# A change to a kernel

A Trainium2 kernel in raw Bass for eight cores. Each change is traced through the code before it is run; then its result is given, and at the end why.

## The inputs

The reference program's inputs, by name, type and shape, before any split over the cores:

~~~text
L0_attn_x: float32 [4, 2048, 2048]
L0_attn_w_qkv: float32 [2048, 6144]
L0_attn_w_g: float32 [2048, 2048]
L0_attn_w_proj: float32 [2048, 2048]
L0_attn_gn_weight: float32 [2048]
L0_attn_gn_bias: float32 [2048]
L0_ffn_simple_bias: float32 [2048]
L0_ffn_w_down: float32 [32, 2048]
L0_ffn_w_up: float32 [2048, 32]
L0_ffn_w_router: float32 [3, 2048]
L0_ffn_ln1_scale: float32 [2048]
L0_ffn_ln1_bias: float32 [2048]
L0_ffn_wq: float32 [2048, 2048]
L0_ffn_wk: float32 [2048, 2048]
L0_ffn_wv: float32 [2048, 2048]
L0_ffn_wo: float32 [2048, 2048]
L0_ffn_ln2_scale: float32 [2048]
L0_ffn_ln2_bias: float32 [2048]
L0_ffn_w_ff1: float32 [8192, 2048]
L0_ffn_w_ff2: float32 [2048, 8192]
~~~

## The kernel

This version passes the check below. Parts that the changes do not touch are left out, as marked.

~~~python
import numpy as np
import ml_dtypes
from contextlib import ExitStack
import concourse.bass as bass
import concourse.mybir as mybir
from concourse import bacc
from concourse.bass_utils import run_bass_kernel_spmd
F32 = mybir.dt.float32
BF16 = mybir.dt.bfloat16
I32 = mybir.dt.int32
U32 = mybir.dt.uint32
AF = mybir.ActivationFunctionType
ALU = mybir.AluOpType
AX = mybir.AxisListType
P = 128
BFDT = ml_dtypes.bfloat16
C = 2048
CT = 16
H = 16
EPS = 1e-5
SKIP = 1.0e6
LOG_EXP = "natural_log_exp_and_others"
U_RV, U_RKT, U_PJ, U_FV = 0, 16, 32, 48
U_RK, U_RQ, U_G, U_FQ, U_FK, U_WO = 64, 80, 96, 112, 128, 144
U_F1, U_F2, U_WD, U_N = 160, 224, 288, 289
# ... lines 26 to 30 left out
B_SEL = B_A0 + 17
def chunks(total, w=512):
    return [(o, min(w, total - o)) for o in range(0, total, w)]
class Role:
    def __init__(self, left, own, parts):
        self.L, self.OT = left, own
# ... lines 37 to 44 left out
        self.NR = len(parts)
# ... lines 46 to 49 left out
    def plan(self):
        self.plan_s0()
        self.plan_pieces()
        self.plan_ffn()
        self.plan_units()
    def plan_s0(self):
        L, TT = self.L, self.TT
        it = []
        def v(p, t):
            it.append(("V", p, t))
            if 1 <= t <= L:
                it.append(("S", p, t - 1))
# ... lines 62 to 95 left out
        def put(at, *x):
            extra.setdefault(min(at, len(gates) - 1), []).extend(x)
# ... lines 98 to 129 left out
    def plan_ffn(self):
# ... lines 131 to 162 left out
        for h in range(H):
            big = [x for x in ph[h + 1] if x[0] in ("FK", "FV")]
            T = 4 * len(big)
# ... lines 166 to 172 left out
    def plan_units(self):
        L, TT = self.L, self.TT
        un, self.umap = [], {}
        slot_of = {}
        def add(key, src, slot, rel):
            self.umap[key] = len(un)
            un.append((src, slot, rel))
# ... lines 180 to 198 left out
        for ct in range(CT):
# ... lines 200 to 214 left out
        def fv(g):
            for q in range(4):
                add(("FV", g, q), U_FV + g * 4 + q, vs[q], ("fp", self.fidx[("FV", g, TT - 1)]))
        def fk(h):
            add(("FK", h), U_FK + h, kk[h % 4], ("fp", self.fidx[("FK", h, len(self.all_ch) - 1)]))
# ... lines 220 to 229 left out
        for ct in range(CT):
            add(("WO", ct), U_WO + ct, s[k % 8], ("wo", (ct, self.NR - 1)))
            k += 1
        for q in range(4):
            for i in range(16):
                add(("F1", q * 16 + i), U_F1 + q * 16 + i, s[k % 8], ("f1", (q * 16 + i, self.NR - 1)))
                k += 1
            for ct in range(CT):
                add(("F2", q, ct), U_F2 + q * 16 + ct, s[k % 8], ("f2", (q, ct, self.NR - 1)))
                k += 1
        self.units = un
        def after(m):
            u = max(self.umap[x[:2]] for x in self.pieces[:m + 1] if x[0] in ("K", "Q", "G"))
            return u + 8
        ex = {}
        ex.setdefault(after(self.pidx[("R1",)]), []).append(("wup",))
        for st in range(self.OT):
            m = self.pidx[("R2", self.range_of[st])]
            if st >= 2:
                m = max(m, self.pidx[("TS", st - 2, 1)])
            ex.setdefault(after(m), []).append(("slot", st))
        self.rows = [(k, st) for st in range(self.OT) for k in ("x0", "s", "x1")]
        u = self.umap[("FK", 2)]
        for i, x in enumerate(self.rows):
            ex.setdefault(u + i // 2, []).append(("row",) + x)
        self.extra = ex
        GS = 4 * self.NR
        self.back = {}
        for g in range(3):
            for j in range(1, GS):
                a, e = (j - 1) * self.OT // (GS - 1), j * self.OT // (GS - 1)
                i = (g + 1) * GS + j
                self.back[(i // self.NR, i % self.NR)] = [(g, st) for st in range(a, e)]
        f1 = [(f, r) for r in range(self.NR) for f in range(4)]
        f1 += [(f, r) for f in range(4, 16) for r in range(self.NR)]
        self.ff = [("F1", f, r) for f, r in f1]
        for q in range(4):
            if q:
                self.ff += [("F1", f, r) for f in range(q * 16, q * 16 + 16) for r in range(self.NR)]
            for ct in range(CT):
                self.ff += [("F2", q, ct, r) for r in range(self.NR)]
        self.ffidx = {x: n for n, x in enumerate(self.ff)}
ROLES = [Role(0, 10, [4, 3, 3]), Role(10, 6, [3, 3])]
class Count:
    def __init__(self):
        self.full, self.known = False, {}
        self.now = {}
    def up(self, sem, key, n=1):
        self.now[sem] = self.now.get(sem, 0) + n
        self.known[sem, key] = self.now[sem]
        return n
    def at(self, sem, key):
        return self.known[sem, key] if self.full else 1
class Sems:
    def __init__(self, nc, es):
        self.nc, self.es, self.have = nc, es, {}
    def __getitem__(self, name):
        if name not in self.have:
            self.have[name] = self.es.enter_context(self.nc.semaphore("s_" + name))
        return self.have[name]
class Mem:
    def __init__(self, nc, tag):
        self.nc, self.tag, self.top = nc, tag, 16512
        self.peak = 0
    def new(self, name, shape, dtype):
        n = 1
        for s in shape[1:]:
            n *= s
        b = n * (2 if dtype == BF16 else 4)
        b = (b + 31) // 32 * 32
        t = self.nc.alloc_sbuf_tensor_at(self.tag + name, list(shape), dtype, offset=self.top)
        self.top += b
        self.peak = max(self.peak, self.top)
        assert self.top <= 229344, (name, self.top)
        return t
class Bufs:
    def __init__(self, nc, r, tag, ps):
        m = Mem(nc, tag)
        L, OT, TT, OWN, TK = r.L, r.OT, r.TT, r.OWN, r.TK
# ... lines 309 to 337 left out
        self.ring = [m.new(f"ring{i}", [P, C], BF16) for i in range(8)]
# ... lines 339 to 418 left out
        W = max(w for _, _, _, w in r.ranges)
# ... lines 420 to 431 left out
        if L:
            assert m.top <= z2
            m.top = z3d
            self.vg = [m.new(f"vg{i}", [P, TT, 512], BF16) for i in range(2)]
# ... lines 436 to 441 left out
            self.sts = m.new("sts", [P, C], BF16)
        m.top = x0
        self.x2 = m.new("x2", [P, CT, OWN], F32)
        assert m.top <= z2
        m.top = z2
        self.x2n = m.new("x2n", [P, CT, OWN], BF16)
        m.top = z3
        self.h = m.new("h", [P, 16, OWN], BF16)
        m.top = z3 + 4 * OWN * 2
        self.xr = [m.new(f"xr{i}", [P, OWN], BF16) for i in range(3)]
        self.xc = [m.new(f"xc{i}", [P, W], BF16) for i in range(3)]
        self.xq = [m.new(f"xq{i}", [P, W], BF16) for i in range(3)]
        ztb = m.top
        self.ta = [m.new(f"ta{i}", [P, 2, W], F32) for i in range(2)]
        self.ms = m.new("ms", [P, OWN], F32)
        self.rv = m.new("rv", [P, OWN], F32)
        m.top = z3 + 4 * OWN * 2
        self.tb = [m.new(f"tb{i}", [P, 2, W], BF16) for i in range(2)]
        assert m.top <= ztb
        m.top = z2
        self.sgb = m.new("sgb", [P, 4, OWN], BF16)
        self.xo = [m.new("xo0", [P, OT, 512], F32)]
        self.sv = m.new("sv", [P, OT, 512], BF16)
        assert m.top <= z3
        m.top = x0
        self.xo += [m.new(f"xo{g}", [P, OT, 512], F32) for g in range(1, 4)]
        self.peak = m.peak
class Body:
    def __init__(self, r, b, d, s, c):
        self.r, self.b, self.d, self.s, self.c = r, b, d, s, c
    def slot(self, key):
        return self.r.units[self.r.umap[key]][1]
    def wsem(self, key):
        return "w%d" % self.slot(key)
    def fvec(self, k, ct):
        return self.b.cf[:, F_VEC + k * CT + ct:F_VEC + k * CT + ct + 1]
    def fcol(self, k):
        return self.b.cf[:, k:k + 1]
    def bf(self, bank):
        return self.b.ps[bank][:].bitcast(BF16)
    def freed(self, m):
        kind = self.r.pieces[m][0]
        if kind in ("K", "Q"):
            return "pfd", m
        if kind in ("G", "MK", "RR", "PB", "PR"):
            return "pfa", m
        if kind == "TS":
            return ("tsa" if self.r.pieces[m][2] == 0 else "tsd"), m
        return "pfx", m
    def pe_s0(self, pe):
# ... lines 492 to 495 left out
        for x in r.s0:
            kind, t = x[0], x[-1]
            if kind == "T":
                pe.wait_ge(s["xn"], c.at("xn", t))
                if t:
                    pe.wait_ge(s["ta"], c.at("ta", t - 1))
                for k in range(8):
                    i = pe.transpose(self.bf(6)[:, k * P:(k + 1) * P],
                                     b.xt[t % r.NX][:, k * P:(k + 1) * P], eye)
                i.then_inc(s["tp"], c.up("tp", (t, 0)))
                if t:
                    pe.wait_ge(s["td"], c.at("td", t - 1))
                for k in range(8):
                    i = pe.transpose(self.bf(7)[:, k * P:(k + 1) * P],
                                     b.xt[t % r.NX][:, (k + 8) * P:(k + 9) * P], eye)
                i.then_inc(s["tp"], c.up("tp", (t, 1)))
                continue
            p = x[1]
# ... lines 514 to 527 left out
            if t == 0:
                for q in range(4):
                    w = (name, p, q)
                    pe.wait_ge(s[self.wsem(w)], c.at(self.wsem(w), w))
            pe.wait_ge(s["ta"], c.at("ta", t))
            pe.wait_ge(s["td"], c.at("td", t))
            if n >= 4:
# ... lines 535 to 541 left out
    def act_s0(self, act):
# ... lines 543 to 545 left out
        for t in range(r.TT):
# ... lines 547 to 552 left out
            if t:
                act.wait_ge(s["tp"], c.at("tp", (t - 1, 0)))
                act.activation(b.xn[:, 0:8, (t - 1) * P:t * P],
                               self.bf(6).rearrange("p (a n) -> p a n", n=P),
                               AF.Copy).then_inc(s["ta"], c.up("ta", t - 1))
            act.wait_ge(s["nm"], c.at("nm", t))
            act.wait_ge(s["rs"], c.at("rs", t))
            if t >= r.NX:
                act.wait_ge(s["tp"], c.at("tp", (t - r.NX, 1)))
                if t - r.NX >= r.L:
                    row = "row%d" % (t % r.NX)
# ... lines 564 to 566 left out
        t = r.TT
        act.wait_ge(s["tp"], c.at("tp", (t - 1, 0)))
        act.activation(b.xn[:, 0:8, (t - 1) * P:t * P],
                       self.bf(6).rearrange("p (a n) -> p a n", n=P),
                       AF.Copy).then_inc(s["ta"], c.up("ta", t - 1))
        act.wait_ge(s["rp0"], c.at("rp0", 2))
        act.activation(b.rp[:], b.lv[:], AF.Ln, bias=self.fcol(F_EPS1),
# ... lines 574 to 620 left out
    def dve_router(self, dve, k):
        r, b, s, c = self.r, self.b, self.s, self.c
        o, j = divmod(k, 2)
        x = (r.TT + o) % 3
        dve.wait_ge(s["x%d" % x], c.at("x%d" % x, ("r", o)))
        dve.wait_ge(s["dve"], c.at("dve", ("wd", j)))
        dve.scalar_tensor_tensor(b.w0[:], b.xb[x][:], b.mv[:, r.L + o, 0:1], b.wr[:, j, :],
                                 op0=ALU.subtract, op1=ALU.mult,
                                 accum_out=b.dl[:, j, o:o + 1]).then_inc(s["rt"], c.up("rt", k))
    def dve_s0(self, dve):
# ... lines 631 to 636 left out
        def stats(t):
            dve.wait_ge(s["x%d" % (t % 3)], c.at("x%d" % (t % 3), t))
            if t:
                dve.wait_ge(s["mv"], c.at("mv", t - 1))
            for k in range(4):
                i = dve.bn_stats(b.bn[:, k, :], b.xb[t % 3][:, k * 512:(k + 1) * 512])
            i.then_inc(s["dve"], c.up("dve", ("bn", t)))
            dve.wait_ge(s["dve"], c.at("dve", ("bn", t)))
            dve.bn_aggr(b.mv[:, t, :], b.bn[:]).then_inc(s["mv"], c.up("mv", t))
        def shift(t):
            dve.wait_ge(s["rs"], c.at("rs", t))
            dve.tensor_scalar(b.nm[:, t:t + 1], b.mv[:, t, 0:1], b.rs[:, t:t + 1], -1.0,
                              op0=ALU.mult, op1=ALU.mult).then_inc(s["nm"], c.up("nm", t))
# ... lines 650 to 652 left out
        for x in seq[:nt]:
            if x[0] == "T":
                t = x[1]
                dve.wait_ge(s["tp"], c.at("tp", (t, 1)))
                dve.tensor_copy(b.xn[:, 8:16, t * P:(t + 1) * P],
                                self.bf(7).rearrange("p (a n) -> p a n", n=P)
# ... lines 659 to 669 left out
        while n < len(r.groups):
            self.dve_group(dve, n)
            n += 1
            if n == first + 2:
                for j in range(2):
                    dve.wait_ge(s["wr"], c.at("wr", 2))
                    dve.tensor_tensor(b.wr[:, j, :], b.w0[:], b.wr[:, j, :],
                                      op=ALU.subtract).then_inc(s["dve"], c.up("dve", ("wd", j)))
            if n > first + 2 and k < 2 * r.OT:
                self.dve_router(dve, k)
# ... lines 680 to 685 left out
        ta, tb, tc = b.mt[:, 0, :], b.mt[:, 1, :], b.mt[:, 2, :]
        dve.wait_ge(s["rt"], c.at("rt", 2 * r.OT - 1))
        dve.tensor_scalar(ta, d1, 0.0, None, op0=ALU.is_ge).then_inc(s["dve"], c.up("dve", ("dm", 0)))
        dve.tensor_scalar(tb, d2, 0.0, None, op0=ALU.is_ge).then_inc(s["dve"], c.up("dve", ("dm", 1)))
        dve.tensor_tensor(tc, d2, d1, op=ALU.is_ge).then_inc(s["dve"], c.up("dve", ("dm", 2)))
        dve.wait_ge(s["dve"], c.at("dve", ("dm", 2)))
        dve.tensor_tensor(m0, ta, tb, op=ALU.mult).then_inc(s["dve"], c.up("dve", ("dm", 3)))
        dve.wait_ge(s["dve"], c.at("dve", ("dm", 3)))
        dve.tensor_tensor(ta, m0, tc, op=ALU.mult).then_inc(s["dve"], c.up("dve", ("dm", 4)))
        dve.wait_ge(s["dve"], c.at("dve", ("dm", 4)))
        dve.tensor_tensor(m1, tc, ta, op=ALU.subtract).then_inc(s["dve"], c.up("dve", ("dm", 5)))
        dve.wait_ge(s["dve"], c.at("dve", ("dm", 5)))
        dve.tensor_tensor(tb, m0, m1, op=ALU.add).then_inc(s["dve"], c.up("dve", ("dm", 6)))
        dve.wait_ge(s["dve"], c.at("dve", ("dm", 6)))
        dve.tensor_scalar(m2, tb, -1.0, 1.0, op0=ALU.mult, op1=ALU.add).then_inc(s["dve"], c.up("dve", ("dm", 7)))
        dve.wait_ge(s["dve"], c.at("dve", ("dm", 7)))
        dve.tensor_copy(b.m2[:, 0, 0:r.OT], m2).then_inc(s["dve"], c.up("dve", ("dm", 8)))
        k = 9
        for (t0, nt, _, _) in r.ranges:
# ... lines 705 to 712 left out
        for i, (t0, nt, _, _) in enumerate(r.ranges):
# ... lines 714 to 721 left out
        dve.wait_ge(s["cst"], c.at("cst", 1))
        dve.tensor_copy(c6[:, 0:r.OT, 3:4], rp.unsqueeze(2)).then_inc(s["dve"], c.up("dve", ("d6", 0)))
        dve.wait_ge(s["dve"], c.at("dve", ("d6", 0)))
        dve.tensor_tensor(b.mt[:, 1, :].unsqueeze(2), rp.unsqueeze(2), c6[:, 0:r.OT, 3:4],
                          op=ALU.subtract).then_inc(s["dve"], c.up("dve", ("d6", 1)))
        dve.wait_ge(s["dve"], c.at("dve", ("d6", 1)))
        dve.tensor_copy(c6[:, 0:r.OT, 4:5], b.mt[:, 1, :].unsqueeze(2)).then_inc(s["dve"], c.up("dve", ("d6", 2)))
        dve.wait_ge(s["dve"], c.at("dve", ("d6", 2)))
        dve.tensor_tensor(c6[:, 0:r.OT, 5:6], b.mt[:, 1, :].unsqueeze(2), c6[:, 0:r.OT, 4:5],
                          op=ALU.subtract).then_inc(s["dve"], c.up("dve", ("d6", 3)))
    def sp_s0(self, sp):
        r, b, d, s, c = self.r, self.b, self.d, self.s, self.c
# ... lines 734 to 739 left out
        def left_table(k):
            if k >= len(r.kgroups):
                return
            _, p, t = r.kgroups[k]
            if k >= 3:
                sp.wait_ge(s["ge"], c.at("ge", r.gidx[r.kgroups[k - 3]]))
            sp.dma_start(out=b.tk[k % 3][:], in_=d["tabk"][p, t]
                         ).then_inc(s["tk%d" % (k % 3)], c.up("tk%d" % (k % 3), k, 16))
# ... lines 748 to 755 left out
        for t in range(r.TT):
# ... lines 757 to 772 left out
            if r.L and t and nk < r.L:
                left_table(nk)
                nk += 1
        sp.wait_ge(s["tp"], c.at("tp", (r.TT - 1, 1)))
        for t in range(r.TT - r.NX, r.TT):
            sp.wait_ge(s["row%d" % (t % r.NX)], c.at("row%d" % (t % r.NX), t))
# ... lines 779 to 1053 left out
    def dve_bias(self, dve):
        b, s, c = self.b, self.s, self.c
        dve.wait_ge(s["sbr"], c.at("sbr", 1))
        dve.wait_ge(s["wup"], c.at("wup", 0))
        dve.tensor_copy(b.wup[32:33, :], b.stg[32:33, :]).then_inc(s["dve"], c.up("dve", ("ws", 0)))
        dve.tensor_copy(b.wup[64:65, :], b.stg[64:65, :]).then_inc(s["dve"], c.up("dve", ("ws", 1)))
        dve.wait_ge(s["dve"], c.at("dve", ("ws", 1)))
        dve.tensor_tensor(b.wup[64:65, :], b.stg[64:65, :], b.wup[64:65, :],
                          op=ALU.subtract).then_inc(s["dve"], c.up("dve", ("ws", 2)))
    def dve_ahead(self, dve, m):
        r, b, s, c = self.r, self.b, self.s, self.c
        kind, i = r.pieces[m][0], r.pieces[m][-1]
        if kind in ("PB", "PR", "RR"):
# ... lines 1067 to 1074 left out
            if last:
                dve.wait_ge(s["pc"], c.at("pc", last[-1]))
            for k in range(nt):
                dve.tensor_scalar(b.dg[k][:], b.cf[:, F_EYE:F_EYE + P], col[:, t0 + k:t0 + k + 1],
                                  None, op0=ALU.mult).then_inc(s["dg"], c.up("dg", (m, k)))
        elif kind == "R2":
            t0, nt, _, w = r.ranges[i]
# ... lines 1082 to 1106 left out
        c0, cw = r.own_ch[ch]
# ... lines 1108 to 1126 left out
        t0, nt, _, w = r.ranges[k]
# ... lines 1128 to 1134 left out
        def col(i):
            return b.sb6[:, 0:nt, i:i + 1]
        def to(t):
            return t[:, t0:t0 + nt].unsqueeze(2)
# ... lines 1139 to 1180 left out
    def sp_slots(self, sp):
        r, b, d, s, c = self.r, self.b, self.d, self.s, self.c
        m = r.pidx[("TS", r.OT - 1, 0)]
        sp.wait_ge(s["tsa"], c.at("tsa", m))
        sp.wait_ge(s["tsd"], c.at("tsd", m + 1))
        for k in range(4):
            sp.dma_start(out=d["xs"][:, k * 4 * r.OWN:(k + 1) * 4 * r.OWN].rearrange(
                "p (a n) -> p a n", n=r.OWN), in_=b.xs[:, k * 4:k * 4 + 4, :]
            ).then_inc(s["xsd"], c.up("xsd", k, 16))
# ... lines 1190 to 1222 left out
    def act_s3(self, act):
        r, b, s, c = self.r, self.b, self.s, self.c
        N = 4 * r.OT
# ... lines 1226 to 1240 left out
    def dve_s3(self, dve):
        r, b, s, c = self.r, self.b, self.s, self.c
        N = 4 * r.OT
# ... lines 1244 to 1262 left out
    def norm_steps(self):
        r = self.r
        st = [("s", ct, 0, r.OWN) for ct in range(CT)]
        return st + [("t", ct, c0, cw) for ct in range(CT) for c0, cw in r.all_ch]
    def norm_due(self, n):
        r = self.r
        each = 4 * len(r.all_ch)
        p, t = divmod(n, r.OT)
        if p == 0:
            return CT * (t + 1) // r.OT
        if p < 4:
            return CT + (p - 1) * each + each * (t + 1) // r.OT
        return CT + 3 * each + min(each, (n - 4 * r.OT + 2) // 2)
    def dve_norm(self, dve, k, x):
        r, b, s, c = self.r, self.b, self.s, self.c
        kind, ct, c0, cw = x
# ... lines 1279 to 1286 left out
        dve.scalar_tensor_tensor(t, t, self.fvec(LN1S, ct), sc, op0=ALU.mult, op1=ALU.mult
                                 ).then_inc(s["dn"], c.up("dn", k))
    def act_norm(self, act, k, x):
        b, s, c = self.b, self.s, self.c
        kind, ct, c0, cw = x
        t = b.xs[:, ct, :] if kind == "s" else b.xn[:, ct, c0:c0 + cw]
        act.wait_ge(s["dn"], c.at("dn", k))
        act.activation(t, t, AF.Identity, bias=self.fvec(LN1B, ct)).then_inc(s["an"], c.up("an", k))
    def sp_s3(self, sp):
        r, b, d, s, c = self.r, self.b, self.d, self.s, self.c
        N = 4 * r.OT
        def load(n):
            p, t = divmod(n, r.OT)
            x = n % 3
            if n >= 3:
                sp.wait_ge(s["yd"], c.at("yd", n - 3))
            sp.dma_start(out=b.xp[x][:], in_=d["x_all"][(r.L + t) * P:(r.L + t + 1) * P,
                                                       p * 512:(p + 1) * 512]
                         ).then_inc(s["xl%d" % x], c.up("xl%d" % x, n, 16))
# ... lines 1306 to 1318 left out
    def width(self, ap, k):
        return ap.shape_from_register(self.regs[k])
    def pe_regs(self, pe):
        r, b, s, c = self.r, self.b, self.s, self.c
        pe.wait_ge(s["dve"], c.at("dve", ("nr", 0)))
        self.regs = []
        for k in range(r.NR):
            val = pe.value_load(b.nreg[0:1, k:k + 1], min_val=1, max_val=r.ranges[k][3])
            reg = pe.shape_register(k)
            pe.move_shape([reg], [[(1, val)]])
            self.regs.append(reg)
# ... lines 1330 to 1350 left out
    def pe_qnorm(self, pe, n):
        r, b, s, c = self.r, self.b, self.s, self.c
        h, k = divmod(n, r.NR)
        cw = r.ranges[k][3]
        if n == 0:
            pe.wait_ge(s["pz"], c.at("pz", ("q", r.NR - 1)))
        pe.wait_ge(s["q2"], c.at("q2", n))
        pe.matmul(self.width(b.ps[2 + k][:, 0:cw], k), b.cb[:, B_SEL + 15 - h:B_SEL + 143 - h],
                  self.width(b.q2[n % 2][:, 0:cw], k), start=(h == 0), stop=(h == H - 1)
                  ).then_inc(s["qn"], c.up("qn", n))
    def act_q(self, act):
        r, b, s, c = self.r, self.b, self.s, self.c
        for n in range(H * r.NR):
            h, k = divmod(n, r.NR)
            _, _, c0, cw = r.ranges[k]
            act.wait_ge(s["fq"], c.at("fq", n))
            act.activation(b.q[:, h, c0:c0 + cw], b.ps[5 + n % 3][:, 0:cw], AF.Copy,
                           scale=float(P) ** -0.5).then_inc(s["qe"], c.up("qe", n))
            for i in range(self.norm_due(4 * r.OT + n - 1), self.norm_due(4 * r.OT + n)):
                self.act_norm(act, i, self.norm_steps()[i])
# ... lines 1371 to 1385 left out
    def pe_s4(self, pe):
# ... lines 1387 to 1393 left out
        for m, x in enumerate(r.fpieces):
# ... lines 1395 to 1423 left out
            else:
                h, ch = x[1], x[2]
                cw = r.all_ch[ch][1]
                pe.wait_ge(s["k2"], c.at("k2", r.fidx[("FK", h, ch)]))
                pe.matmul(ps[:, 0:cw], ones, b.k2[(h * nk + ch) % 2][:, 0:cw], start=True,
                          stop=True).then_inc(s["fp"], c.up("fp", m))
# ... lines 1430 to 1433 left out
    def rows_landed(self, e):
        s, c = self.s, self.c
        N = 4 * self.r.OT
        for x in range(3):
            n = max(q for q in range(N) if q % 3 == x)
            e.wait_ge(s["so%d" % x], c.at("so%d" % x, n))
            e.wait_ge(s["out%d" % x], c.at("out%d" % x, n))
    def ffreed(self, m):
        x = self.r.fpieces[m]
        if x[0] == "FK":
            return [("ke", m)]
        if x[0] == "FV":
            return [("fve", m)]
        return [("kmx", m)]
    def pe_tile(self, pe, ti, ones):
        r, b, s, c = self.r, self.b, self.s, self.c
        nk = len(r.all_ch)
        if ti < H * r.TL:
# ... lines 1452 to 1454 left out
            if i == 0:
                pe.wait_ge(s["ke"], c.at("ke", r.fidx[("FK", h, nk - 1)]))
                pe.wait_ge(s["pz"], c.at("pz", ("s4", 7)))
                pe.wait_ge(s["sqn"], c.at("sqn", ("q", r.NR - 1)))
                pe.wait_ge(s["ck"], c.at("ck", h))
            if ti >= 2:
                pe.wait_ge(s["ex"], c.at("ex", ti - 2))
            sc = self.width(b.ps[2 + ti % 2][:, 0:cw], k)
            pe.matmul(sc, b.fk[h % 2][:, j * P:(j + 1) * P], self.width(b.q[:, h, c0:c0 + cw], k),
# ... lines 1464 to 1471 left out
        _, _, c0, cw = r.ranges[k]
# ... lines 1473 to 1475 left out
        else:
            pe.wait_ge(s["ex"], c.at("ex", ti))
        if j == 0:
            if g >= 2:
# ... lines 1480 to 1488 left out
    def masked(self, i):
        k, j = self.r.tiles[i]
        return j >= self.r.L + self.r.ranges[k][0]
# ... lines 1492 to 1510 left out
        for k, (_, _, c0, cw) in enumerate(r.ranges):
# ... lines 1512 to 1547 left out
    def act_tile(self, act, ti):
        r, b, s, c = self.r, self.b, self.s, self.c
        if ti < H * r.TL:
# ... lines 1551 to 1555 left out
            act.activation(b.pb[ti % 6][:, 0:cw], b.ps[2 + ti % 2][:, 0:cw], AF.Exp
                           ).then_inc(s["ex"], c.up("ex", ti))
        ti -= 3
        if ti < 0:
# ... lines 1560 to 1564 left out
        cw = r.ranges[k][3]
# ... lines 1566 to 1573 left out
    def dve_s4(self, dve):
# ... lines 1575 to 1581 left out
        for what, x in self.ffn_steps():
# ... lines 1583 to 1589 left out
            if x[0] == "FK":
# ... lines 1591 to 1593 left out
                if h >= 2:
                    dve.wait_ge(s["k2"], c.at("k2", r.fidx[("FK", h - 2, ch)]))
                    dve.wait_ge(s["fs"], c.at("fs", (h - 1) * r.TL - 1))
                dve.tensor_copy(b.fk[h % 2][:, c0:c0 + cw], ps[:, 0:cw]).then_inc(s["ke"], c.up("ke", m))
# ... lines 1598 to 1622 left out
    def dve_tile(self, dve, ti):
        r, b, s, c = self.r, self.b, self.s, self.c
        tm = ti - 1
        if 0 <= tm < H * r.TL and self.masked(tm % r.TL):
# ... lines 1627 to 1629 left out
            p = b.pb[tm % 6][:, 0:cw]
            dve.wait_ge(s["ex"], c.at("ex", tm))
            dve.scalar_tensor_tensor(p, b.posb[:, c0:c0 + cw],
                                     b.cf[:, F_KCOL + o:F_KCOL + o + 1], p, op0=ALU.is_ge,
# ... lines 1634 to 1641 left out
        _, _, c0, cw = r.ranges[k]
# ... lines 1643 to 1646 left out
    def pe_s5(self, pe):
        r, b, s, c = self.r, self.b, self.s, self.c
        mean = b.cb[:, B_MEANC:B_MEANC + P]
        NR = r.NR
        pe.wait_ge(s["cx"], c.at("cx", H * NR - 1))
        steps = [(ct, k) for ct in range(CT) for k in range(NR)]
        for n, (ct, k) in enumerate(steps):
# ... lines 1654 to 1667 left out
    def pe_moments(self, pe, n, mean):
        r, b, s, c = self.r, self.b, self.s, self.c
        ct, k = divmod(n, r.NR)
        cw = r.ranges[k][3]
        pe.wait_ge(s["xq"], c.at("xq", n))
        if n == 0:
            pe.wait_ge(s["pz"], c.at("pz", ("s5", 7)))
        pe.matmul(self.width(b.ps[2 + k][:, 0:cw], k), mean, self.width(b.xc[n % 3][:, 0:cw], k),
                  start=(ct == 0), stop=(ct == CT - 1))
        pe.matmul(self.width(b.ps[5 + k][:, 0:cw], k), mean, self.width(b.xq[n % 3][:, 0:cw], k),
                  start=(ct == 0), stop=(ct == CT - 1)).then_inc(s["mo"], c.up("mo", n))
    def act_s5(self, act):
        r, b, s, c = self.r, self.b, self.s, self.c
        NR = r.NR
        for n in range(CT * NR):
            ct, k = divmod(n, NR)
            _, _, c0, cw = r.ranges[k]
            x2 = b.x2[:, ct, c0:c0 + cw]
            act.wait_ge(s["xe"], c.at("xe", n))
            if n >= 3:
                act.wait_ge(s["mo"], c.at("mo", n - 3))
            act.activation(b.xc[n % 3][:, 0:cw], x2, AF.Copy).then_inc(s["xc"], c.up("xc", n))
            act.activation(b.xq[n % 3][:, 0:cw], x2, AF.Square).then_inc(s["xq"], c.up("xq", n))
        for k in range(NR):
            _, _, c0, cw = r.ranges[k]
            rv = b.rv[:, c0:c0 + cw]
            act.wait_ge(s["vr"], c.at("vr", k))
            act.activation(rv, rv, AF.Ln, bias=self.fcol(F_EPS)).then_inc(s["act"], c.up("act", ("v1", k)))
            act.wait_ge(s["act"], c.at("act", ("v1", k)))
            act.activation(rv, rv, AF.Exp, scale=-0.5).then_inc(s["v2"], c.up("v2", k))
            for ct in range(CT):
                n, m = k * CT + ct, (k * CT + ct) // 2
                act.wait_ge(s["tb"], c.at("tb", m))
                act.activation(b.x2n[:, ct, c0:c0 + cw], b.tb[m % 2][:, ct % 2, 0:cw], AF.Identity,
                               bias=self.fvec(LN2B, ct), scale=self.fvec(LN2S, ct)
                               ).then_inc(s["n2"], c.up("n2", n))
    def dve_s5(self, dve):
        r, b, s, c = self.r, self.b, self.s, self.c
        NR = r.NR
        dve.wait_ge(s["act"], c.at("act", ("r1", H * NR - 1)))
        dve.wait_ge(s["cx"], c.at("cx", H * NR - 1))
        for k in range(2, 8):
            dve.memset(b.ps[k][:], 0.0).then_inc(s["pz"], c.up("pz", ("s5", k)))
        for n in range(CT * NR):
            ct, k = divmod(n, NR)
            _, _, c0, cw = r.ranges[k]
            dve.wait_ge(s["wo"], c.at("wo", (ct, k)))
            dve.wait_ge(s["xr%d" % (ct % 3)], c.at("xr%d" % (ct % 3), ct))
            dve.tensor_tensor(b.x2[:, ct, c0:c0 + cw], b.ps[n % 2][:, 0:cw],
                              b.xr[ct % 3][:, c0:c0 + cw], op=ALU.add).then_inc(s["xe"], c.up("xe", n))
        for k in range(NR):
            _, _, c0, cw = r.ranges[k]
            ms, rv = b.ms[:, c0:c0 + cw], b.rv[:, c0:c0 + cw]
            dve.wait_ge(s["mo"], c.at("mo", (CT - 1) * NR + k))
            dve.tensor_copy(ms, b.ps[2 + k][:, 0:cw]).then_inc(s["dve"], c.up("dve", ("vm", (k, 0))))
            dve.wait_ge(s["dve"], c.at("dve", ("vm", (k, 0))))
            dve.tensor_tensor(rv, ms, ms, op=ALU.mult).then_inc(s["dve"], c.up("dve", ("vm", (k, 1))))
            dve.wait_ge(s["dve"], c.at("dve", ("vm", (k, 1))))
            dve.tensor_tensor(rv, b.ps[5 + k][:, 0:cw], rv, op=ALU.subtract).then_inc(s["vr"], c.up("vr", k))
        for k in range(NR):
            _, _, c0, cw = r.ranges[k]
            ms, rv = b.ms[:, c0:c0 + cw], b.rv[:, c0:c0 + cw]
            dve.wait_ge(s["v2"], c.at("v2", k))
            for ct in range(0, CT, 2):
                n = (k * CT + ct) // 2
                ta, tb = b.ta[n % 2][:, :, 0:cw], b.tb[n % 2][:, :, 0:cw]
                dve.tensor_tensor(ta, b.x2[:, ct:ct + 2, c0:c0 + cw],
                                  ms.unsqueeze(1).broadcast_to([P, 2, cw]), op=ALU.subtract
                                  ).then_inc(s["dve"], c.up("dve", ("tA", n)))
                dve.wait_ge(s["dve"], c.at("dve", ("tA", n)))
                if n >= 2:
                    dve.wait_ge(s["n2"], c.at("n2", 2 * n - 3))
                dve.tensor_tensor(tb, ta, rv.unsqueeze(1).broadcast_to([P, 2, cw]), op=ALU.mult
                                  ).then_inc(s["tb"], c.up("tb", n))
    def sp_s4(self, sp):
        r, b, d, s, c = self.r, self.b, self.d, self.s, self.c
        for i, (k, st) in enumerate(r.rows):
            sp.wait_ge(s["gr" + k[0]], c.at("gr" + k[0], i))
            if k == "s":
                sp.dma_start(out=d["s_slot"][st * P:(st + 1) * P, :], in_=b.sts[:]
                             ).then_inc(s["gws"], c.up("gws", i, 16))
            else:
                c0 = int(k[1]) * 1024
                sp.dma_start(out=d["x_slot"][st * P:(st + 1) * P, c0:c0 + 1024], in_=b.stx[:]
                             ).then_inc(s["gwx"], c.up("gwx", i, 16))
    def sp_s5(self, sp):
        r, b, d, s, c = self.r, self.b, self.d, self.s, self.c
        for ct in range(CT):
            x = "xr%d" % (ct % 3)
            if ct >= 3:
                sp.wait_ge(s["xe"], c.at("xe", (ct - 3) * r.NR + r.NR - 1))
            else:
                sp.wait_ge(s["cx"], c.at("cx", H * r.NR - 1))
            sp.dma_start(out=b.xr[ct % 3][:], in_=d["xs"][:, ct * r.OWN:(ct + 1) * r.OWN]
                         ).then_inc(s[x], c.up(x, ct, 16))
    def pe_s6(self, pe):
        r, b, s, c = self.r, self.b, self.s, self.c
        eye = b.cb[:, B_EYE:B_EYE + P]
        pe.wait_ge(s["vr"], c.at("vr", r.NR - 1))
        for n, x in enumerate(r.ff):
            ps = b.ps[n % 6]
            k = x[-1]
            _, _, c0, cw = r.ranges[k]
            if n >= 6:
# ... lines 1772 to 1774 left out
            pe.wait_ge(s[self.wsem(w)], c.at(self.wsem(w), w))
            wt = b.ring[self.slot(w)]
            for kt in range(CT):
                if x[0] == "F1":
                    if x[1] == 0:
                        pe.wait_ge(s["n2"], c.at("n2", k * CT + kt))
                    rhs = b.x2n[:, kt, c0:c0 + cw]
                else:
                    if x[2] == 0:
                        f = r.ffidx[("F1", x[1] * 16 + kt, k)]
                        pe.wait_ge(s["ge1"], c.at("ge1", f))
                    rhs = b.h[:, kt, c0:c0 + cw]
# ... lines 1787 to 1797 left out
    def pe_back(self, pe, g, st, eye):
        r, b, s, c = self.r, self.b, self.s, self.c
        n = g * r.OT + st
        pe.wait_ge(s["sl7"], c.at("sl7", (g * 4 + 3, r.range_of[st])))
        if n >= 2:
            pe.wait_ge(s["yb"], c.at("yb", n - 2))
        for q in range(4):
            i = pe.transpose(self.bf(6 + n % 2)[:, q * P:(q + 1) * P],
                             b.sgb[:, q, st * P:(st + 1) * P], eye)
        i.then_inc(s["tb7"], c.up("tb7", n))
    def gfreed(self, n):
        x = self.r.ff[n]
        return ("ge1", n) if x[0] == "F1" else ("f2e", n)
# ... lines 1811 to 1826 left out
    def dve_s6(self, dve):
        r, b, s, c = self.r, self.b, self.s, self.c
        for n, x in enumerate(r.ff):
# ... lines 1830 to 1835 left out
            if x[1]:
                dve.wait_ge(s["f2e"], c.at("f2e", r.ffidx[("F2", x[1] - 1, x[2], k)]))
            dve.tensor_tensor(x2, b.ps[n % 6][:, 0:cw], x2, op=ALU.add).then_inc(s["f2e"], c.up("f2e", n))
            if x[1] == 3:
                for g, st in r.back.get(x[2:], []):
# ... lines 1841 to 1857 left out
    def sp_s7(self, sp):
# ... lines 1859 to 1862 left out
        for k in ("x", "s"):
            last = [i for i, x in enumerate(r.rows) if x[0][0] == k][-1]
            sp.wait_ge(s["gw" + k], c.at("gw" + k, last))
        for g in range(4):
            if g:
                sp.wait_ge(s["sl7"], c.at("sl7", (g * 4 - 1, r.NR - 1)))
            for k, (t0, nt, _, _) in enumerate(r.ranges):
                if g:
                    sp.wait_ge(s["lx%d" % k], c.at("lx%d" % k, g - 1))
                sp.dma_start(out=b.xo[g][:, t0:t0 + nt, :], in_=xrow[:, t0:t0 + nt, g * 512:(g + 1) * 512]
                             ).then_inc(s["lx%d" % k], c.up("lx%d" % k, g, 16))
            for k, (t0, nt, _, _) in enumerate(r.ranges):
                if g:
                    sp.wait_ge(s["yb"], c.at("yb", (g - 1) * r.OT + t0 + nt - 1))
                sp.dma_start(out=b.sv[:, t0:t0 + nt, :], in_=srow[:, t0:t0 + nt, g * 512:(g + 1) * 512]
                             ).then_inc(s["ls%d" % k], c.up("ls%d" % k, g, 16))
    def pool_units(self, pool):
        r, b, d, s, c = self.r, self.b, self.d, self.s, self.c
        last = {}
        for u, (src, slot, rel) in enumerate(r.units):
            for x in r.extra.get(u, []):
                self.pool_extra(pool, x)
            if u == 4:
                pool.wait_ge(s["xn"], c.at("xn", 4))
            if slot in last:
                f = last[slot]
                pool.wait_ge(s[f[0]], c.at(*f))
            w = "w%d" % slot
            key = [k for k, v in r.umap.items() if v == u][0]
            pool.dma_start(out=b.ring[slot][:], in_=d["wu"][src]).then_inc(s[w], c.up(w, key, 16))
            last[slot] = rel
        self.limit = pool.to_reg(r.OWN * 4 - 1)
        self.rows_landed(pool)
        for g in range(4):
            self.pool_store(pool, g)
        pool.wait_ge(s["oo"], c.at("oo", (3, r.OT - 1)))
    def pool_extra(self, pool, x):
        r, b, d, s, c = self.r, self.b, self.d, self.s, self.c
        if x[0] == "wup":
            pool.wait_ge(s["dve"], c.at("dve", ("slc", 0)))
            pool.memset(b.wup[:], 0.0).then_inc(s["wz"], c.up("wz", 0))
            pool.wait_ge(s["wz"], c.at("wz", 0))
            pool.dma_start(out=b.wup[0:32, :], in_=d["wupT"]).then_inc(s["wup"], c.up("wup", 0, 16))
            return
        if x[0] == "row":
            self.pool_row(pool, x[1], x[2])
            return
        st = x[1]
        g = "xg%d" % (st % 2)
        pool.wait_ge(s["dve"], c.at("dve", ("ix", r.range_of[st])))
        if st == 0:
            for q in range(r.NX):
                row = "row%d" % ((r.TT - 1 - q) % r.NX)
                pool.wait_ge(s[row], c.at(row, r.TT - 1 - q))
        if st >= 2:
            pool.wait_ge(s["pc"], c.at("pc", r.pidx[("TS", st - 2, 1)]))
        pool.indirect_dma_start(
            out=b.xg[st % 2][:], out_offset=None, in_=d["xn_rows"][0:r.OWN, :],
            in_offset=bass.IndirectOffsetOnAxis(ap=b.gx[:, st:st + 1], axis=0)
        ).then_inc(s[g], c.up(g, st, 16))
    def pool_row(self, pool, k, st):
        r, b, d, s, c = self.r, self.b, self.d, self.s, self.c
        i = r.rows.index((k, st))
        same = [j for j in range(i) if r.rows[j][0][0] == k[0]]
        if same:
# ... lines 1928 to 1943 left out
    def pool_store(self, pool, g):
        r, b, d, s, c = self.r, self.b, self.d, self.s, self.c
        for st in range(r.OT):
            pool.wait_ge(s["y7"], c.at("y7", g * r.OT + st))
            pool.indirect_dma_start(
                out=d["out"][0:r.OWN, :].rearrange("t (k n) -> (t k) n", n=512),
                out_offset=bass.IndirectOffsetOnAxis(ap=b.oi[:, g, st:st + 1], axis=0),
                in_=b.xo[g][:, st, :], in_offset=None, bounds_check=self.limit, oob_is_err=False
            ).then_inc(s["oo"], c.up("oo", (g, st), 16))
    def pe(self, pe):
        self.pe_s0(pe)
        self.pe_s1(pe)
        self.pe_s3(pe)
        self.pe_q(pe)
        self.pe_s4(pe)
        self.pe_s5(pe)
        self.pe_s6(pe)
    def act(self, act):
        self.act_s0(act)
        self.act_s1(act)
        self.act_s3(act)
        self.act_q(act)
        self.act_s4(act)
        self.act_s5(act)
        self.act_s6(act)
    def dve(self, dve):
        self.dve_s0(dve)
        self.dve_s1(dve)
        self.dve_s3(dve)
        self.dve_q(dve)
        self.dve_s4(dve)
        self.dve_s5(dve)
        self.dve_s6(dve)
    def sp(self, sp):
        r, s, c = self.r, self.s, self.c
        self.sp_s0(sp)
        self.sp_s1(sp)
        self.sp_s3(sp)
        self.sp_s4(sp)
        self.sp_s5(sp)
        self.sp_s7(sp)
        for x in range(3):
            n = max(q for q in range(4 * r.OT) if q % 3 == x)
            sp.wait_ge(s["out%d" % x], c.at("out%d" % x, n))
        sp.wait_ge(s["oo"], c.at("oo", (3, r.OT - 1)))
    def pool(self, pool):
        self.pool_units(pool)
def program(counts):
    nc = bacc.Bacc("TRN2", target_bir_lowering=False)
    with ExitStack() as es:
        def inp(n, shape, dt=F32):
            return nc.dram_tensor(n, shape, dt, kind="ExternalInput").ap()
        def tmp(n, shape, dt=BF16):
            return nc.dram_tensor(n, shape, dt, kind="Internal").ap()
        d = {
            "x_all": inp("x_all", [2048, C]), "wu": inp("wu", [U_N, P, C]),
            "cf": inp("cf", [P, F_N]), "cb": inp("cb", [P, B_N], BF16),
            "tabf": inp("tabf", [H, P, 4 * 1280], BF16),
            "tabk": inp("tabk", [4, 10, P, 2, 512], BF16),
            "wr": inp("wr", [3, C]), "wupT": inp("wupT", [32, C]), "sbias": inp("sbias", [1, C]),
            "role": inp("role", [1, 1], I32),
            "xn_rows": tmp("xn_rows", [1280, C]), "s_rows": tmp("s_rows", [1280, C]),
            "xs": tmp("xs_rows", [P, CT * 1280]),
            "x_slot": tmp("x_slot", [1280, C], F32), "s_slot": tmp("s_slot", [1280, C]),
            "out": nc.dram_tensor("out_own", [1280, C], F32, kind="ExternalOutput").ap(),
        }
        ps = [es.enter_context(nc.psum_tensor(f"ps{k}", [P, 512], F32)) for k in range(8)]
        s = Sems(nc, es)
        bodies = [Body(r, Bufs(nc, r, t, ps), d, s, cn)
                  for r, t, cn in zip(ROLES, ("a_", "b_"), counts)]
        block = es.enter_context(nc.Block())
        def pick(e):
            return e.If(e.value_load(d["role"], min_val=0, max_val=1) == 0)
        @block.tensor
        def _(e):
            with pick(e):
                bodies[0].pe(e)
            with e.Else():
                bodies[1].pe(e)
            e.nop()
        @block.scalar
        def _(e):
            with pick(e):
                bodies[0].act(e)
            with e.Else():
                bodies[1].act(e)
            e.nop()
        @block.vector
        def _(e):
            with pick(e):
                bodies[0].dve(e)
            with e.Else():
                bodies[1].dve(e)
            e.nop()
        @block.sync
        def _(e):
            with pick(e):
                bodies[0].sp(e)
            with e.Else():
                bodies[1].sp(e)
            e.nop()
        @block.gpsimd
        def _(e):
            with pick(e):
                bodies[0].pool(e)
            with e.Else():
                bodies[1].pool(e)
            e.nop()
    return nc
def build():
    counts = [Count(), Count()]
    program(counts)
    for c in counts:
        c.full, c.now = True, {}
    return program(counts)
def unit_cols(w):
    n = w.shape[1] // P
    return w.reshape(CT, P, n, P).transpose(2, 1, 0, 3).reshape(n, P, C)
def unit_rows(w):
    return w.reshape(4, 4, P, 4, 512).transpose(3, 0, 2, 1, 4).reshape(16, P, C)
# ... lines 2064 to 2069 left out
    wu = np.empty((U_N, P, C), np.float32)
# ... lines 2071 to 2088 left out
def tables(role):
# ... lines 2090 to 2096 left out
    sign = np.tile(np.concatenate([np.ones(64), -np.ones(64)]), H)
    def cs(t):
        sc = dim_scale[None, pair] ** (t[:, None] / 512.0)
        a = t[:, None] * inv_freq[None, pair]
        return np.cos(a) * sc, np.sin(a) * sc
# ... lines 2102 to 2137 left out
    up = (np.arange(P)[:, None] <= np.arange(P)[None, :])
# ... lines 2139 to 2162 left out
    for core in range(8):
# ... lines 2164 to 2170 left out
def kernel(**inputs):
    nc = build()
    res = run_bass_kernel_spmd(nc, host_inputs(inputs), core_ids=list(range(8)))
    out = np.empty((4, 2048, C), np.float32)
    for core in range(8):
        r = ROLES[core % 2]
        out[core // 2, r.L * P:r.L * P + r.OWN] = res.results[core]["out_own"][0:r.OWN]
    return out
~~~

## The check

Each version is built for the chip and then run in the instruction-level simulator with its race detector on. The run must end, and the outputs must be finite and agree with the reference within bounds. A version can fail by a data race, a semaphore race, a deadlock, NaN or inf, wrong values, a read of memory that it has not written, or a refusal by the build. The simulator fills memory that was never written with NaN and refuses most reads of bytes that still belong to an earlier tile. The race detector takes semaphore waits and drains, with what follows from them, as order. Queue order serves between TensorE's matmuls and transposes, except in the row-tile case below; on another engine it does not order a compute instruction's write after an earlier compute instruction's read, whatever the distance. It also counts as data races, when nothing orders them, two engines on one PSUM bank and 32-partition quadrant, reads included; two matmuls from different row tiles of one tiling mode into one bank and quadrant; and two Pool instructions in which different Q7 cores both read or both write the same 16 partitions, the cores being counted from each operand's start partition. A wait on an engine's compute instruction covers its earlier compute instructions. Most reads of SBUF or PSUM bytes last written under another tensor's name are refused, padding included.

## Change 1, to the kernel above

~~~diff
--- before.py
+++ after.py
@@ -252,6 +252,19 @@
         u = self.umap[("FK", 2)]
         for i, x in enumerate(self.rows):
             ex.setdefault(u + i // 2, []).append(("row",) + x)
+        self.early = [U_F1 + u for u in range(128) if u % 8 < 5] if L else []
+        room = []
+        if L:
+            for p in range(1, 4):
+                room += [(("RKT", p, 3), 5), (("RV", p, 3), 3)]
+            room += [(("Q", h), 1) for h in range(0, H, 2)] + [(("G", ct), 1) for ct in range(0, CT, 2)]
+            room += [(("FK", h), 4) for h in (4, 5, 6, 8, 9, 10, 12, 13, 14, 15)]
+        i = 0
+        for key, n in room:
+            for _ in range(n):
+                ex.setdefault(self.umap[key] + 1, []).append(("cast", i))
+                i += 1
+        assert i == len(self.early)
         self.extra = ex
         GS = 4 * self.NR
         self.back = {}
@@ -457,6 +470,8 @@
         self.rv = m.new("rv", [P, OWN], F32)
         m.top = z3 + 4 * OWN * 2
         self.tb = [m.new(f"tb{i}", [P, 2, W], BF16) for i in range(2)]
+        self.tp = m.new("tp", [P, 2, W], F32)
+        self.tq = m.new("tq", [P, 2, W], BF16)
         assert m.top <= ztb
         m.top = z2
         self.sgb = m.new("sgb", [P, 4, OWN], BF16)
@@ -1697,8 +1712,13 @@
             act.activation(rv, rv, AF.Exp, scale=-0.5).then_inc(s["v2"], c.up("v2", k))
             for ct in range(CT):
                 n, m = k * CT + ct, (k * CT + ct) // 2
-                act.wait_ge(s["tb"], c.at("tb", m))
-                act.activation(b.x2n[:, ct, c0:c0 + cw], b.tb[m % 2][:, ct % 2, 0:cw], AF.Identity,
+                if self.on_pool(m):
+                    act.wait_ge(s["tq"], c.at("tq", m))
+                    src = b.tq
+                else:
+                    act.wait_ge(s["tb"], c.at("tb", m))
+                    src = b.tb[self.turn(m) % 2]
+                act.activation(b.x2n[:, ct, c0:c0 + cw], src[:, ct % 2, 0:cw], AF.Identity,
                                bias=self.fvec(LN2B, ct), scale=self.fvec(LN2S, ct)
                                ).then_inc(s["n2"], c.up("n2", n))
     def dve_s5(self, dve):
@@ -1730,13 +1750,17 @@
             dve.wait_ge(s["v2"], c.at("v2", k))
             for ct in range(0, CT, 2):
                 n = (k * CT + ct) // 2
-                ta, tb = b.ta[n % 2][:, :, 0:cw], b.tb[n % 2][:, :, 0:cw]
+                if self.on_pool(n):
+                    continue
+                u = self.turn(n)
+                ta, tb = b.ta[u % 2][:, :, 0:cw], b.tb[u % 2][:, :, 0:cw]
                 dve.tensor_tensor(ta, b.x2[:, ct:ct + 2, c0:c0 + cw],
                                   ms.unsqueeze(1).broadcast_to([P, 2, cw]), op=ALU.subtract
                                   ).then_inc(s["dve"], c.up("dve", ("tA", n)))
                 dve.wait_ge(s["dve"], c.at("dve", ("tA", n)))
-                if n >= 2:
-                    dve.wait_ge(s["n2"], c.at("n2", 2 * n - 3))
+                if u >= 2:
+                    before = [q for q in range(n) if not self.on_pool(q)][-2]
+                    dve.wait_ge(s["n2"], c.at("n2", 2 * before + 1))
                 dve.tensor_tensor(tb, ta, rv.unsqueeze(1).broadcast_to([P, 2, cw]), op=ALU.mult
                                   ).then_inc(s["tb"], c.up("tb", n))
     def sp_s4(self, sp):
@@ -1750,6 +1774,33 @@
                 c0 = int(k[1]) * 1024
                 sp.dma_start(out=d["x_slot"][st * P:(st + 1) * P, c0:c0 + 1024], in_=b.stx[:]
                              ).then_inc(s["gwx"], c.up("gwx", i, 16))
+    def on_pool(self, n):
+        return n % 3 == 2
+    def turn(self, n):
+        return sum(not self.on_pool(q) for q in range(n))
+    def pool_s5(self, pool):
+        r, b, s, c = self.r, self.b, self.s, self.c
+        last = None
+        pool.wait_ge(s["mo"], c.at("mo", CT * r.NR - 1))
+        for k in range(r.NR):
+            _, _, c0, cw = r.ranges[k]
+            pool.wait_ge(s["v2"], c.at("v2", k))
+            for ct in range(0, CT, 2):
+                n = (k * CT + ct) // 2
+                if not self.on_pool(n):
+                    continue
+                tp, tq = b.tp[:, :, 0:cw], b.tq[:, :, 0:cw]
+                if last is not None:
+                    pool.wait_ge(s["tq"], c.at("tq", last))
+                pool.tensor_tensor(tp, b.x2[:, ct:ct + 2, c0:c0 + cw],
+                                   b.ms[:, c0:c0 + cw].unsqueeze(1).broadcast_to([P, 2, cw]),
+                                   op=ALU.subtract).then_inc(s["tp2"], c.up("tp2", n))
+                pool.wait_ge(s["tp2"], c.at("tp2", n))
+                if last is not None:
+                    pool.wait_ge(s["n2"], c.at("n2", 2 * last + 1))
+                pool.tensor_tensor(tq, tp, b.rv[:, c0:c0 + cw].unsqueeze(1).broadcast_to([P, 2, cw]),
+                                   op=ALU.mult).then_inc(s["tq"], c.up("tq", n))
+                last = n
     def sp_s5(self, sp):
         r, b, d, s, c = self.r, self.b, self.d, self.s, self.c
         for ct in range(CT):
@@ -1884,12 +1935,20 @@
                 self.pool_extra(pool, x)
             if u == 4:
                 pool.wait_ge(s["xn"], c.at("xn", 4))
+            if u == r.umap[("F1", 8)]:
+                self.pool_s5(pool)
             if slot in last:
                 f = last[slot]
                 pool.wait_ge(s[f[0]], c.at(*f))
             w = "w%d" % slot
             key = [k for k, v in r.umap.items() if v == u][0]
-            pool.dma_start(out=b.ring[slot][:], in_=d["wu"][src]).then_inc(s[w], c.up(w, key, 16))
+            if src in r.early:
+                if src == r.early[0]:
+                    pool.wait_ge(s["cast"], c.at("cast", len(r.early) - 1))
+                pool.dma_start(out=b.ring[slot][:], in_=d["wf"][r.early.index(src)]
+                               ).then_inc(s[w], c.up(w, key, 16))
+            else:
+                pool.dma_start(out=b.ring[slot][:], in_=d["wu"][src]).then_inc(s[w], c.up(w, key, 16))
             last[slot] = rel
         self.limit = pool.to_reg(r.OWN * 4 - 1)
         self.rows_landed(pool)
@@ -1898,6 +1957,10 @@
         pool.wait_ge(s["oo"], c.at("oo", (3, r.OT - 1)))
     def pool_extra(self, pool, x):
         r, b, d, s, c = self.r, self.b, self.d, self.s, self.c
+        if x[0] == "cast":
+            pool.dma_start(out=d["wf"][x[1]], in_=d["wu"][r.early[x[1]]]
+                           ).then_inc(s["cast"], c.up("cast", x[1], 16))
+            return
         if x[0] == "wup":
             pool.wait_ge(s["dve"], c.at("dve", ("slc", 0)))
             pool.memset(b.wup[:], 0.0).then_inc(s["wz"], c.up("wz", 0))
@@ -2005,6 +2068,7 @@
             "xn_rows": tmp("xn_rows", [1280, C]), "s_rows": tmp("s_rows", [1280, C]),
             "xs": tmp("xs_rows", [P, CT * 1280]),
             "x_slot": tmp("x_slot", [1280, C], F32), "s_slot": tmp("s_slot", [1280, C]),
+            "wf": tmp("wf", [80, P, C]),
             "out": nc.dram_tensor("out_own", [1280, C], F32, kind="ExternalOutput").ap(),
         }
         ps = [es.enter_context(nc.psum_tensor(f"ps{k}", [P, 512], F32)) for k in range(8)]
~~~

### Trace

1. The hunks in order.
   - `plan_units`: adds `early` (unit numbers), and `room` appends `("cast", i)` extras.
   - `Bufs`: adds `tp` (F32) and `tq` (BF16), both `[P, 2, W]`, after `tb`.
   - `act_s5`: reads `tq` or `tb[turn % 2]`, with waits on `tq` or `tb`.
   - `dve_s5`: skips pairs on Pool, re-indexes `ta`/`tb`, and changes its `n2` wait.
   - New `on_pool`, `turn` and `pool_s5`: semaphores `tp2` and `tq`.
   - `pool_units`: calls `pool_s5` before unit `("F1", 8)`, and loads some units from `wf` after a `cast` wait.
   - `pool_extra`: DRAM-to-DRAM DMA from `wu` to `wf`.
   - `program`: adds `wf`, BF16, `[80, P, C]`.

2. Does the cast count match? `early` takes 5 of each 8 of 128, so 80 for the role with `L` = 10. `room` gives 3·(5+3) = 24, then 8 for `Q`, 8 for `G`, and 10·4 = 40 for `FK`, 80 in all. With `L` = 0 both are empty and the assert sees 0 == 0. Units 160..287 span F1 and F2, so `r.early.index(src)` runs 0..79, inside `wf`.

3. Does the single wait cover all casts? `c.at("cast", 79)` is the count recorded when cast 79 is issued. Cast 79 hangs at `umap[("FK", 15)] + 1`, last of its four. It equals 80·16 = 1280 if `FK` 15 is the latest of the listed units; the lines that call `fk` are left out. `room` lists them as R, Q and G, then `FK` rising, which agrees with the printed stage order. WO units follow, so that index exists and is before F1. With 1280 as the total of every increment, no partial completion of another DMA can meet the wait, which answers the warning about shared DMA semaphores.

4. Is the wait before the first `wf` read? F1 units are added first with `U_F1 + 0`, which is `early[0]` = 160, so unit `("F1", 0)` takes the wait and all other early units come later on the same queue. Each `wf[i]` is written whole under that name. The cast is F32 to BF16 from Pool; the Trainium skill's DMA page makes casting a GpSimd (software descriptor) feature, which this is. The later load is BF16 to BF16. Ring slot reuse still waits on `last[slot]`.

5. Space: role a has `OWN` = 1280, `W` = 512. `ztb` lies 3·2560 + 6·1024 = 13824 bytes above the base. `tb` takes 4096, `tp` 4096, `tq` 2048, together 10240. Role b: `OWN` = 768, `W` = 384, limit 9216, used 7680. `assert m.top <= ztb` holds, and `ta`, `ms`, `rv` stay untouched.

6. Who last used the bytes of `tp` and `tq`? In role a `tp` is 4096..8192, over `xr1`, `xr2` and the start of `xc0`; `tq` is 8192..10240, over `xc`. Pool waits `mo` of n = CT·NR−1. That matmul waited `xq` n, ACT's instruction after `xc` n; ACT waited `xe` n, DVE's last read of `xr`. PE's reads of `xc` end by that same `mo`. All earlier accesses are ordered.

7. Are Pool's inputs complete? `x2` comes from `xe`, covered above. `ms` is written by DVE before `vr` k; ACT waits `vr` and ends with `v2` k on `rv`. Pool waits `v2` k, so both are covered. All operands are in SBUF, start at partition 0, and are F32 in with F32 or BF16 out, so the engine may take them. No Q7 core crosses partitions.

8. Pool's loop in role a: pairs 2, 5, ..., 23. At n = 2 `last` is None: subtract into `tp`, wait `tp2`, multiply into `tq`. At n = 5: waiting `tq` of 2 means `tp` has been read; waiting `n2` of 5 means ACT has finished columns 4 and 5 from `tq`. At n = 23 the same with 20. The first write to `tq` needs step 6 only. This closes both reuse hazards.

9. DVE slots: n = 0, 1, 3, 4, 6 have turns 0, 1, 2, 3, 4. At n = 3 `before` is 0 and the wait is `n2` 1; at n = 4, pair 1; at n = 6 the earlier list 0, 1, 3, 4 gives 3, `n2` 7, slot 0, last used by turn 2. At n = 22 the turn is 15 and `before` is 19, turn 13, the same slot. ACT uses `turn(m) % 2`, identical. For `ta`, the wait on `tA` of the intervening turn covers the multiply two turns back, as it was issued earlier on DVE.

10. Can it hang? Before `pool_s5`, Pool has loaded F1 0..7, whose slot waits are WO releases in PE's s5. `pool_s5` needs `mo` (PE s5), `v2` and earlier `n2`. ACT takes k outermost: `v2` k, then its pairs. Pool pair 2 needs only `mo`, `v2` 0; ACT then reaches pair 3, on which DVE n = 6 depends. For k = 1, ACT issues `v2` after finishing k = 0, which Pool and DVE have by then supplied. PE's F1 0 is already loaded, and F1 8's slot release is awaited only after `pool_s5`. No cycle appears.

11. What later overwrites these bytes? `h` columns from 4 on lie over `tb`, `tp`, `tq`, `ta`, `ms`, `rv`. `ff` puts f = 0..3 for every range first; f = 0 waits every `n2` of each range, so the f = 4 matmul follows all `n2`. ACT waited `tq` or `tb` for every pair, and Pool's multiply is its last read of `tp`, `x2`, `ms` and `rv`. An `h` write after that matmul is therefore ordered; the `ge1` lines of `act_s6` are left out. The `x2` update in `dve_s6` consumes F2 results, which come later still.

12. Names: `cast`, `tq`, `tp2`, and tensors `tp`, `tq`, do not recur in the printed lines as semaphores or tensors of the same kind (the semaphore `tp` is a different object). A clash in omitted lines cannot be judged.

13. Weighing: no fault was found. The riskiest new access is Pool's write of `tp` and `tq` over `xr` and `xc`, closed by `pool.wait_ge(s["mo"], c.at("mo", CT * r.NR - 1))`. The remaining doubt is omitted code: unit order around `FK` 15, and name clashes. The forecast is a pass.

Verdict before the run: it passes the check (chance of passing: 85 in 100).

### Result

The version passed the check. It also gave the right result on a Trainium2 chip.

## Why change 1 passed

A near version failed with a data race:

~~~text
RaceCondition: Single-core race (core 0)
WRITE(a_tq_200) without proper synchronization with prior op READ(a_xc1_188) which is PE instruction #9426, but this WRITE is only synchronized with PE instructions through #9425.
Prior Instruction I-12592 :  PE Matmult wait:S[s_xq]>=47 out=[dt.float32@ps3_set:[[512, 128], [1, 384]]$shape1] in=[dt.bfloat16@a_xc1_188_set:[[512, 128], [1, 384]]$shape1, dt.bfloat16@a_cb_50_set+896:[[1376, 128], [1, 128]]] start_tensor_calc=False stop_tensor_calc=True tile_size=(128, 128) tile_position=(0, 0) 
[cut]
~~~

From that version to this one:

~~~diff
--- before.py
+++ after.py
@@ -1782,4 +1782,5 @@
         r, b, s, c = self.r, self.b, self.s, self.c
         last = None
+        pool.wait_ge(s["mo"], c.at("mo", CT * r.NR - 1))
         for k in range(r.NR):
             _, _, c0, cw = r.ranges[k]
~~~

The risky place is the overlay. In role a, counted from the start of `xr`, `xc1` covers 8704..9728 and `xc2` 9728..10752, while the new `tq` covers 8192..10240. The existing `tb` ends at 4096, inside `xr1`, so `tb` never overlay `xc`.

In the near version, pair 2 began after `v2` 0. That follows `vr` 0, and DVE sets `vr` 0 after `mo` for n = 45 only, from `(CT - 1) * NR + k` with k = 0. PE's reads for n = 46 and 47 remained unordered. The message names n = 46: `s_xq` at 47, output `ps3` (`2 + k`, k = 1), 384 wide, reading `a_xc1_188`. Pool was synchronized with PE only through #9425, one short of #9426.

The added `pool.wait_ge(s["mo"], c.at("mo", CT * r.NR - 1))` waits for n = 47, whose second matmul carries the increment. A wait on an engine's compute instruction covers its earlier compute instructions, a rule of the check, so both remaining reads are closed. The Trainium skill's architecture page says engines run in parallel and synchronize only through semaphores. No chip run of the near version is shown.

The trace in hindsight. The forecast was right. Step 6 decided it: it laid `tq` over `xc` and closed PE's reads with `mo` at n = CT·NR−1, the line that the near version lacks.

One phrase in step 11 is false: "Pool's multiply is its last read of `tp`, `x2`, `ms` and `rv`". The multiply reads only `tp` and `rv`. The subtract reads `x2` and `ms` and is complete earlier through `tp2`, so the ordering stands. The recounted sizes, 80 casts, pairs and turns agree.

Step 3 rested on the left-out unit order around `FK` 15, and steps 11 and 12 on left-out `ge1` lines and names. The pass settles these for the simulator.

To carry over. When a new scratch buffer is laid over buffers that another engine still reads per range, check that the writer waits for the last range's reads, and not only for a value derived from the first range.
